# A change to a kernel

A Trainium2 kernel in Tile for eight cores. Each change is traced through the code before it is run; then its result is given, and at the end why.

## The inputs

From the reference program:

~~~python
kernel_name = 'mk_adaln_d1_jaxref_r8_6d157e'
~~~

The reference program's inputs, by name, type and shape, before any split over the cores:

~~~text
L0_attn_x: bfloat16 [2, 1024, 128]
L0_attn_Wk: bfloat16 [128, 128]
L0_attn_Wq: bfloat16 [128, 128]
L0_attn_Wv: bfloat16 [128, 128]
L0_attn_Wo: bfloat16 [128, 128]
L0_attn_bo: bfloat16 [128]
L0_attn_kln_w: bfloat16 [8]
L0_attn_kln_b: bfloat16 [8]
L0_attn_qln_w: bfloat16 [8]
L0_attn_qln_b: bfloat16 [8]
L0_ffn_router_w: bfloat16 [128, 8]
L0_ffn_w1: bfloat16 [8, 128, 512]
L0_ffn_b1: bfloat16 [8, 512]
L0_ffn_w2: bfloat16 [8, 512, 128]
L0_ffn_b2: bfloat16 [8, 128]
L0_c: bfloat16 [2, 128]
L0_wmod: bfloat16 [128, 768]
~~~

## The kernel

This version passes the check below.

~~~python
import numpy as np
import ml_dtypes
import concourse.bass as bass
import concourse.tile as tile
from concourse import mybir
from concourse.kernels.custom_comms.mesh import tile_mesh_allgather_device
F32 = mybir.dt.float32
BF = mybir.dt.bfloat16
U32 = mybir.dt.uint32
ACT = mybir.ActivationFunctionType
OP = mybir.AluOpType
AX = mybir.AxisListType
ENG = mybir.EngineType
GROUPS = [list(range(8))]
P = 128
EPS = 1e-5
ACT_EXPERTS = ((5, 7), (0, 2, 4, 6))
def input_shard_spec():
    return {
        "L0_attn_x": ("core_a", None, None),
        "L0_c": ("core_a", None),
    }
def _const_table():
    p = np.arange(P)
    ident = np.eye(P)
    cen = ident - (p[:, None] // 8 == p[None, :] // 8) / 8.0
    blk8 = (p[:, None] // 8 == p[None, :] // 8) / 8.0
    strict = (p[:, None] < p[None, :]) * 1.0
    hm = (p[:, None] // 8 == np.arange(16)[None, :]) * 1.0
    io = np.broadcast_to(np.arange(8.0)[None, :], (P, 8))
    sel = np.array([[0.0 if q % 8 in s else 1.0 for s in ACT_EXPERTS] for q in p])
    return np.concatenate([ident, cen, blk8, strict, hm, io, sel], 1).astype(ml_dtypes.bfloat16)
def _core_table():
    out = np.zeros((8, P, P + 24))
    k = np.arange(P)
    m = np.arange(32)
    for pid in range(8):
        b, j = pid // 4, pid % 4
        out[pid, :32, :P] = np.where(k[None, :] <= 4 * m[:, None] + j, 0.0, -1.0e30)
        for r in range(8):
            rb, rj = r // 4, r % 4
            out[pid, :, P + r] = rb == b
            out[pid, :, P + 8 + r] = rb == b and rj <= j
            out[pid, :, P + 16 + r] = rb < b
    return out.astype(ml_dtypes.bfloat16)
def kernel(tc: tile.TileContext, ins: dict, outs: list) -> None:
    nc = tc.nc
    x = ins["L0_attn_x"]
    out = outs[0]
    pid = nc.partition_id()
    j = pid % 4
    ctab = nc.inline_tensor(_const_table(), name="ctab")
    ptab = nc.inline_tensor(_core_table(), name="ptab")
    with (
        tc.tile_pool(name="cst", bufs=1) as cst,
        tc.tile_pool(name="wk", bufs=2) as wk,
        tc.tile_pool(name="pp", bufs=4) as pp,
        tc.tile_pool(name="sc", bufs=2, space=bass.MemoryType.PSUM) as scp,
        tc.tile_pool(name="nd", bufs=1, space=bass.MemoryType.PSUM) as ndp,
        tc.tile_pool(name="mm", bufs=3, space=bass.MemoryType.PSUM) as mmp,
    ):
        xa = cst.tile([P, 8, P], BF, name="xa")
        x3 = x[0].rearrange("(k p) d -> p k d", p=P)
        cT = cst.tile([P, 1], BF, name="cT")
        ct = cst.tile([P, 4 * P + 26], BF, name="ct")
        wmod = cst.tile([P, 6 * P], BF, name="wmod")
        wkq = cst.tile([P, 2, P], BF, name="wkq")
        wv = cst.tile([P, P], BF, name="wv")
        nc.sync.dma_start(xa[:, 0:2, :], x3[:, 0:2, :])
        nc.scalar.dma_start(xa[:, 2:4, :], x3[:, 2:4, :])
        nc.scalar.dma_start(cT[:], ins["L0_c"][:, :].rearrange("a d -> d a"))
        nc.sync.dma_start(ct[:], ctab[:, :])
        nc.sync.dma_start(wmod[:, 0 : 2 * P], ins["L0_wmod"][:, 0 : 2 * P])
        nc.sync.dma_start(wkq[:, 0, :], ins["L0_attn_Wk"][:, :])
        nc.sync.dma_start(wkq[:, 1, :], ins["L0_attn_Wq"][:, :])
        nc.sync.dma_start(xa[:, 4:8, :], x3[:, 4:8, :])
        nc.sync.dma_start(wv[:], ins["L0_attn_Wv"][:, :])
        nc.sync.dma_start(wmod[:, 2 * P : 6 * P], ins["L0_wmod"][:, 2 * P : 6 * P])
        ident = ct[:, 0:P]
        cen = ct[:, P : 2 * P]
        blk8 = ct[:, 2 * P : 3 * P]
        strict = ct[:, 3 * P : 4 * P]
        hmask = ct[:, 4 * P : 4 * P + 16]
        eidx = ct[:, 4 * P + 16 : 4 * P + 24]
        esel = ct[:, 4 * P + 24 : 4 * P + 26]
        lnw = cst.tile([P, 4], BF, name="lnw")
        for i, n in enumerate(["L0_attn_kln_w", "L0_attn_qln_w", "L0_attn_qln_b"]):
            src = ins[n][:]
            nc.gpsimd.dma_start(
                lnw[:, i : i + 1],
                bass.AP(tensor=src.tensor, offset=src.offset, ap=[[0, 16], [1, 8], [1, 1]]),
            )
        pt = cst.tile([P, P + 24], BF, name="pt")
        nc.sync.dma_start(pt[:], ptab[bass.ds(pid, 1), :, :].rearrange("a p f -> (a p) f"))
        cmask = pt[:, 0:P]
        wo = cst.tile([P, P], BF, name="wo")
        nc.sync.dma_start(wo[:], ins["L0_attn_Wo"][:, :])
        bo = cst.tile([P, P], BF, name="bo")
        nc.sync.dma_start(bo[:], ins["L0_attn_bo"][:].partition_broadcast(P))
        xq = cst.tile([P, 2, P], BF, name="xq")
        nc.sync.dma_start(
            xq[:].unsqueeze(2),
            x[0].rearrange("(q p j) d -> p q j d", q=2, j=4)[:, :, bass.ds(j, 1), :],
        )
        rw = cst.tile([P, 8], BF, name="rw")
        nc.sync.dma_start(rw[:], ins["L0_ffn_router_w"][:, :])
        b1n = cst.tile([P, 512], BF, name="b1n")
        nc.gpsimd.memset(b1n[:], 0.0)
        nc.sync.dma_start(b1n[0:8, :], ins["L0_ffn_b1"][:, :])
        b2t = cst.tile([P, P], BF, name="b2t")
        nc.gpsimd.memset(b2t[:], 0.0)
        nc.sync.dma_start(b2t[0:8, :], ins["L0_ffn_b2"][:, :])
        w1 = cst.tile([P, 8, 512], BF, name="w1")
        w2 = cst.tile([P, 8, 4, P], BF, name="w2")
        for e in range(0, 8, 2):
            nc.sync.dma_start(w1[:, e : e + 2, :], ins["L0_ffn_w1"][e : e + 2].rearrange("e d f -> d e f"))
            nc.sync.dma_start(
                w2[:, e : e + 2], ins["L0_ffn_w2"][e : e + 2].rearrange("e (p t) d -> p e t d", t=4)
            )
        w1v = w1[:].rearrange("p e (f t) -> p e t f", t=4)
        order = tc.manual_schedule(engines={ENG.PE, ENG.Activation, ENG.DVE, ENG.Pool})
        order.__enter__()
        nc.scalar.preload_act_table_set("natural_log_exp_and_others")
        wz = cst.tile([P, P], BF, name="wz")
        nc.vector.memset(wz[:], 0.0)
        def warm(k):
            wp = mmp.tile([P, P], F32, tag="mm", name="wp")
            for _ in range(4 * k):
                nc.tensor.matmul(wp[:], wz[:], wz[:], start=True, stop=True)
        epsc = cst.tile([P, 1], F32, name="epsc")
        nc.vector.memset(epsc[:], EPS)
        nhalf = cst.tile([P, 4], F32, name="nhalf")
        nc.vector.memset(nhalf[:], -0.5)
        c01 = cst.tile([P, 2, 2], F32, name="c01")
        nc.vector.memset(c01[:, :, 0:1], 0.0)
        nc.vector.memset(c01[:, :, 1:2], 1.0)
        vx = cst.tile([P, 8, 16, 9], BF, name="vx")
        nc.vector.memset(vx[:, :, :, 8:9], 1.0)
        pbd = cst.tile([P, 3, 2, 8, P], BF, name="pbd")
        for i in range(3):
            nc.vector.memset(pbd[:, i, :, :, 0 : 32 * (i + 1)], 0.0)
        ones = cst.tile([P, P], BF, name="ones")
        nc.gpsimd.memset(ones[:], 1.0)
        hmx = cst.tile([P, 16, P], BF, name="hmx")
        for hh in range(2):
            nc.gpsimd.tensor_copy(
                hmx[:, 8 * hh : 8 * hh + 8], hmask[:, 8 * hh : 8 * hh + 8].unsqueeze(2).to_broadcast([P, 8, P])
            )
        qsc = cst.tile([P, 2], F32, name="qsc")
        kws = wk.tile([P, 1], F32, name="kws")
        nc.gpsimd.tensor_scalar(kws[:], lnw[:, 0:1], 8.0 ** -0.5, None, OP.mult)
        nc.gpsimd.tensor_tensor(qsc[:], lnw[:, 1:3], kws[:].to_broadcast([P, 2]), OP.mult)
        es = cst.tile([P, 2], F32, name="es")
        idf = cst.tile([P, P], F32, name="idf")
        nc.gpsimd.tensor_copy(es[:], esel)
        nc.gpsimd.tensor_copy(idf[:], ident)
        st = wk.tile([P, 8, 6], F32, name="st")
        mv = wk.tile([P, 8, 2], F32, name="mv")
        rs = wk.tile([P, 8], F32, name="rs")
        xn = cst.tile([P, 8, P], BF, name="xn")
        hT = cst.tile([P, 8, P], BF, name="hT")
        def ln_stats(hf):
            for kt in range(4 * hf, 4 * hf + 4):
                nc.vector.bn_stats(st[:, kt, :], xa[:, kt, :])
            for kt in range(4 * hf, 4 * hf + 4):
                nc.vector.bn_aggr(mv[:, kt, :], st[:, kt, :])
        def ln_rs(hf):
            ks = slice(4 * hf, 4 * hf + 4)
            nc.gpsimd.tensor_scalar(rs[:, ks], mv[:, ks, 1], EPS, None, OP.add)
            nc.gpsimd.tensor_tensor(rs[:, ks], rs[:, ks], nhalf[:], OP.pow)
        def ln_xn(eng, kt):
            eng.tensor_scalar(
                xn[:, kt, :], xa[:, kt, :], mv[:, kt, 0:1], rs[:, kt : kt + 1], OP.subtract, OP.mult
            )
        def ln_tp(kt, tp):
            nc.tensor.transpose(tp[:, kt % 4, :], xn[:, kt, :], ident)
        def ln_h(k0, k1, tp):
            nc.vector.tensor_scalar(
                hT[:, k0:k1, :], tp[:, k0 % 4 : k0 % 4 + k1 - k0, :], mc[:, 1:2], mc[:, 0:1], OP.mult, OP.add
            )
        se = wk.tile([P, 1], F32, name="se")
        sil = cst.tile([P, 1], BF, name="sil")
        mc = cst.tile([P, 4], F32, name="mc")
        def modulation(g):
            modc = mmp.tile([P, 2], F32, tag="mm", name="modc")
            for n in range(2):
                i = 3 * g + n
                nc.tensor.matmul(modc[:, n : n + 1], wmod[:, i * P : (i + 1) * P], sil[:], start=True, stop=True)
            nc.vector.tensor_tensor(mc[:, 2 * g : 2 * g + 2], modc[:], c01[:, 0, :], OP.add)
        gg = cst.tile([P, 2, P], F32, name="gg")
        wog = cst.tile([P, P], BF, name="wog")
        xqg = cst.tile([P, 2, P], F32, name="xqg")
        silb = cst.tile([P, P], BF, name="silb")
        grow = []
        def gates_mm():
            grow.append(mmp.tile([P, 2, P], F32, tag="mm", name="modr"))
            for g in range(2):
                nc.tensor.matmul(
                    grow[0][:, g, :], silb[:], wmod[:, (2 + 3 * g) * P : (3 + 3 * g) * P], start=True, stop=True
                )
        def gates():
            mr = wk.tile([P, 2, P], F32, name="mr")
            nc.vector.tensor_copy(mr[:], grow[0][:])
            for g in range(2):
                sg = wk.tile([P, P], F32, name="sg")
                ab = wk.tile([P, P], F32, name="ab")
                nc.gpsimd.tensor_scalar(sg[:], mr[:, g, :], 0.0, 2.0, OP.is_ge, OP.mult)
                nc.gpsimd.tensor_scalar(sg[:], sg[:], -1.0, None, OP.add)
                nc.gpsimd.tensor_tensor(ab[:], sg[:], mr[:, g, :], OP.mult)
                nc.gpsimd.tensor_scalar(ab[:], ab[:], 0.25, None, OP.max)
                nc.gpsimd.tensor_tensor(gg[:, g, :], sg[:], ab[:], OP.mult)
                if g == 0:
                    nc.gpsimd.tensor_tensor(wog[:], wo[:], gg[:, 0, :], OP.mult)
                    bog = wk.tile([P, P], F32, name="bog")
                    nc.gpsimd.tensor_tensor(bog[:], bo[:], gg[:, 0, :], OP.mult)
                    for qt in range(2):
                        nc.gpsimd.tensor_tensor(xqg[:, qt, :], xq[:, qt, :], bog[:], OP.add)
        wT = cst.tile([P, 2, P], BF, name="wT")
        wc = cst.tile([P, 2, P], BF, name="wc")
        kT = cst.tile([P, 8, P], BF, name="kT")
        qp = cst.tile([P, 2, P], BF, name="qp")
        qm = cst.tile([P, 2, 16, P], BF, name="qm")
        hTj = hT[:].rearrange("p k (m j) -> p k m j", j=4)
        class KProj:
            def __init__(self, k0, k1, pool, tag):
                self.k0, self.k1, self.n = k0, k1, (k1 - k0) * P
                self.pool, self.tag = pool, tag
            def mm(self):
                self.pt = self.pool.tile([P, 2, self.n], F32, tag=self.tag, name="kps")
                self.ps, self.vs = self.pt[:, 0, :], self.pt[:, 1, :]
                nc.tensor.matmul(
                    self.ps[:],
                    wc[:, 0, :],
                    hT[:, self.k0 : self.k1, :].rearrange("p a b -> p (a b)"),
                    start=True,
                    stop=True,
                )
            def sq(self):
                self.sqt = wk.tile([P, self.n], BF, tag="sq", name="sq")
                nc.scalar.activation(self.sqt[:], self.ps[:], ACT.Square)
            def var(self):
                nc.tensor.matmul(self.vs[:], blk8, self.sqt[:], start=True, stop=True)
            def ln(self):
                self.rk = wk.tile([P, self.n], F32, tag="rk", name="rk")
                nc.scalar.activation(self.rk[:], self.vs[:], ACT.Ln, bias=epsc[:])
            def exp(self):
                nc.scalar.activation(self.rk[:], self.rk[:], ACT.Exp, scale=-0.5)
            def mul(self):
                nc.vector.tensor_tensor(
                    kT[:, self.k0 : self.k1, :].rearrange("p a b -> p (a b)"), self.ps[:], self.rk[:], OP.mult
                )
        class QProj(KProj):
            def __init__(self, qt):
                KProj.__init__(self, 0, 1, mmp, "mm")
                self.qt = qt
            def mm(self):
                self.pt = mmp.tile([P, 2, P], F32, tag="mm", name="qps")
                self.ps, self.vs = self.pt[:, 0, :], self.pt[:, 1, :]
                nc.tensor.matmul(
                    self.ps[:].rearrange("p (a b c) -> p a b c", b=32, c=1),
                    wc[:, 1, :],
                    hTj[:, 4 * self.qt : 4 * self.qt + 4, :, bass.ds(j, 1)],
                    start=True,
                    stop=True,
                )
            def mul(self):
                self.qh = wk.tile([P, P], F32, name="qh")
                nc.vector.tensor_tensor(self.qh[:], self.ps[:], self.rk[:], OP.mult)
            def aff(self):
                nc.vector.tensor_scalar(qp[:, self.qt, :], self.qh[:], qsc[:, 0:1], qsc[:, 1:2], OP.mult, OP.add)
        def mask_q(qt, h0, h1, eng=nc.vector):
            eng.tensor_tensor(
                qm[:, qt, h0:h1, :],
                qp[:, qt, :].unsqueeze(1).to_broadcast([P, h1 - h0, P]),
                hmx[:, h0:h1, :],
                OP.mult,
            )
        class VProj:
            def __init__(self, hf):
                self.hf = hf
            def mm(self):
                pool, tag = (scp, "sc") if self.hf == 0 else (mmp, "mm")
                self.ps = pool.tile([P, 4, P], F32, tag=tag, name="vps")
                for kt in range(4):
                    nc.tensor.matmul(self.ps[:, kt, :], hT[:, 4 * self.hf + kt, :], wv[:], start=True, stop=True)
            def ev(self, act):
                k = 4 * self.hf
                o = vx[:, k : k + 4, :, 0:8].rearrange("p k h i -> p (k h) i")
                i = self.ps[:].rearrange("p k (h i) -> p (k h) i", i=8)
                if act:
                    nc.scalar.activation(o, i, ACT.Copy)
                else:
                    nc.vector.tensor_copy(o, i)
        nd = ndp.tile([P, 2, 16, 9], F32, name="nd")
        units = [(qt, hh, kt) for qt in range(2) for hh in range(2) for kt in range(4 * qt + 4)]
        spt = {}
        ppt = {}
        def scores(u, c):
            qt, hh, kt = units[u]
            m0 = max(0, 32 * (kt - 4 * qt))
            if u == 0:
                spt[u, c] = mmp.tile([P, 4, P], F32, tag="mm", name="s0")[:]
            elif c == 0:
                s = scp.tile([P, 8, P], F32, tag="sc", name="s")
                spt[u, 0], spt[u, 1] = s[:, 0:4], s[:, 4:8]
                spt[u] = s
            nc.tensor.matmul(
                spt[u, c][:, :, m0:P],
                kT[:, kt, :],
                qm[:, qt, 8 * hh + 4 * c : 8 * hh + 4 * c + 4, m0:P],
                start=True,
                stop=kt < 4 * qt,
                skip_group_check=True,
            )
            if kt >= 4 * qt:
                nc.tensor.matmul(
                    spt[u, c][:, :, m0 : m0 + 32],
                    cmask,
                    ident[:, 0:32].unsqueeze(1).to_broadcast([P, 4, 32]),
                    start=False,
                    stop=True,
                    skip_group_check=True,
                )
        def expo(u):
            qt, hh, kt = units[u]
            i = kt - 4 * qt
            m0 = max(0, 32 * i)
            if i <= 0:
                pb = pp.tile([P, 8, P], BF, tag="pb", name="pb")[:]
            else:
                pb = pbd[:, i - 1, hh]
            if u == 0:
                for c in range(2):
                    nc.scalar.activation(pb[:, 4 * c : 4 * c + 4, :], spt[u, c], ACT.Exp)
            else:
                nc.scalar.activation(pb[:, :, m0:P], spt.pop(u)[:, :, m0:P], ACT.Exp)
            ppt[u] = pb
        def av(u):
            qt, hh, kt = units[u]
            pb = ppt.pop(u)
            for h in range(8):
                nc.tensor.matmul(
                    nd[:, qt, 8 * hh + h, :],
                    pb[:, h, :],
                    vx[:, kt, 8 * hh + h, :],
                    start=(hh, kt, h) == (0, 0, 0),
                    stop=(hh, kt, h) == (1, 4 * qt + 3, 7),
                    skip_group_check=True,
                )
        x1 = cst.tile([P, 2, P], F32, name="x1")
        h2T = cst.tile([P, 2, P], BF, name="h2T")
        em = cst.tile([P, 2, 8], BF, name="em")
        em32 = cst.tile([P, 2, 8], F32, name="em32")
        emp = cst.tile([P, 2, P], BF, name="emp")
        nc.gpsimd.memset(emp[:], 0.0)
        gk = cst.tile([P, 2], F32, name="gk")
        acc = cst.tile([P, 2, P], F32, name="acc")
        class Post:
            def __init__(self, qt):
                self.qt = qt
            def norm(self):
                rd = wk.tile([P, 16], F32, name="rd")
                nc.vector.reciprocal(rd[:], nd[:, self.qt, :, 8])
                self.o = wk.tile([P, 16, 8], BF, name="o")
                nc.vector.tensor_tensor(
                    self.o[:], nd[:, self.qt, :, 0:8], rd[:].unsqueeze(2).to_broadcast([P, 16, 8]), OP.mult
                )
            def tr(self):
                otp = mmp.tile([P, P], BF, tag="mm", name="otp")
                nc.tensor.transpose(otp[:], self.o[:].rearrange("p h i -> p (h i)"), ident)
                self.oT = wk.tile([P, P], BF, name="oT")
                nc.vector.tensor_copy(self.oT[:], otp[:])
            def wo(self):
                op = mmp.tile([P, P], F32, tag="mm", name="op")
                nc.tensor.matmul(op[:], self.oT[:], wog[:], start=True, stop=True)
                xr = x1[:, self.qt, :]
                nc.vector.tensor_tensor(xr, op[:], xqg[:, self.qt, :], OP.add)
                s2 = wk.tile([P, 6], F32, name="s2")
                self.m2 = wk.tile([P, 2], F32, name="m2")
                nc.vector.bn_stats(s2[:], xr)
                nc.vector.bn_aggr(self.m2[:], s2[:])
            def ln(self):
                self.r2 = wk.tile([P, 1], F32, name="r2")
                nc.gpsimd.tensor_scalar(self.r2[:], self.m2[:, 1:2], EPS, None, OP.add)
                nc.gpsimd.tensor_tensor(self.r2[:], self.r2[:], nhalf[:, 0:1], OP.pow)
            def hn(self):
                self.h = wk.tile([P, P], BF, name="hn")
                nc.vector.tensor_scalar(
                    self.h[:], x1[:, self.qt, :], self.m2[:, 0:1], self.r2[:], OP.subtract, OP.mult
                )
            def tr2(self):
                tp = mmp.tile([P, P], BF, tag="mm", name="tp2")
                nc.tensor.transpose(tp[:], self.h[:], ident)
                nc.vector.tensor_scalar(h2T[:, self.qt, :], tp[:], mc[:, 3:4], mc[:, 2:3], OP.mult, OP.add)
        class Route:
            def __init__(self, qt):
                self.qt = qt
            def mm(self):
                self.lg = mmp.tile([P, 8], F32, tag="mm", name="lg")
                nc.tensor.matmul(self.lg[:], h2T[:, self.qt, :], rw[:], start=True, stop=True)
            def pick(self):
                qt = self.qt
                self.ls = wk.tile([P, 8], F32, name="ls")
                nc.vector.tensor_copy(self.ls[:], self.lg[:])
                mx = wk.tile([P, 8], F32, name="mx")
                nc.vector.max(mx[:], self.ls[:])
                ix = wk.tile([P, 8], U32, name="ix")
                nc.vector.max_index(ix[:], mx[:], self.ls[:])
                self.nmx = wk.tile([P, 1], F32, name="nmx")
                nc.vector.tensor_scalar(self.nmx[:], mx[:, 0:1], -1.0, None, OP.mult)
                ixf = wk.tile([P, 1], F32, name="ixf")
                nc.vector.tensor_copy(ixf[:], ix[:, 0:1])
                nc.vector.tensor_scalar(em[:, qt, :], eidx, ixf[:], None, OP.is_equal)
                nc.gpsimd.tensor_copy(emp[:, qt, 0:8], em[:, qt, :])
                nc.gpsimd.tensor_copy(em32[:, qt, :], em[:, qt, :])
            def gate(self):
                ex = wk.tile([P, 8], F32, name="ex")
                sm = wk.tile([P, 1], F32, name="sm")
                nc.scalar.activation(ex[:], self.ls[:], ACT.Exp, bias=self.nmx[:], accum_out=sm[:])
                nc.vector.reciprocal(gk[:, self.qt : self.qt + 1], sm[:])
            def bias(self):
                etp = mmp.tile([P, P], BF, tag="mm", name="etp")
                nc.tensor.transpose(etp[:], emp[:, self.qt, :], ident)
                self.eT = wk.tile([P, P], BF, name="eT")
                nc.vector.tensor_copy(self.eT[:], etp[:])
            def bias2(self):
                yb = mmp.tile([P, P], F32, tag="mm", name="yb")
                nc.tensor.matmul(yb[:], self.eT[:], cb[:, self.qt, :], start=True, stop=True)
                self.yb = wk.tile([P, P], F32, name="ybs")
                nc.scalar.activation(self.yb[:], yb[:], ACT.Copy)
        rk_in = cst.tile([P, 8, P], BF, name="rk_in")
        rk_row = cst.tile([P, 8, P], BF, name="rk_row")
        rk_all = cst.tile([P, 8, P], BF, name="rk_all")
        def rank_weights():
            def bc(k):
                return pt[:, P + 8 * k : P + 8 * k + 8].unsqueeze(2).to_broadcast([P, 8, P])
            on, ii = (t.unsqueeze(1).to_broadcast([P, 8, P]) for t in (strict, ident))
            nc.gpsimd.tensor_tensor(rk_in[:], on, bc(0), OP.mult)
            nc.gpsimd.tensor_tensor(rk_all[:], ii, bc(1), OP.mult)
            nc.gpsimd.tensor_tensor(rk_in[:], rk_in[:], rk_all[:], OP.add)
            nc.gpsimd.tensor_copy(rk_row[:], bc(0))
            nc.gpsimd.tensor_copy(rk_all[:], bc(2))
        b1t = cst.tile([P, 8, 4], BF, name="b1t")
        b1f = cst.tile([P, 8, 4], F32, name="b1f")
        nb1 = cst.tile([P, 8, 4], F32, name="nb1")
        cb = cst.tile([P, 2, P], BF, name="cb")
        bsb = cst.tile([P, P], F32, name="bsb")
        nc.gpsimd.memset(bsb[:], 0.0)
        def bias_in():
            btp0 = mmp.tile([P, 4, P], BF, tag="mm", name="btp0")
            for t in range(4):
                nc.tensor.transpose(btp0[:, t, :], b1n[:].rearrange("e (f t) -> e t f", t=4)[:, t, :], ident)
            nc.vector.tensor_copy(b1t[:].rearrange("p e t -> p t e"), btp0[:, :, 0:8])
            nc.gpsimd.tensor_scalar(nb1[:], b1t[:], -1.0, None, OP.mult)
            nc.gpsimd.tensor_copy(b1f[:], b1t[:])
        def bias_mid(k):
            bps = mmp.tile([P, 2], F32, tag="mm", name="bps")
            for e in (2 * k, 2 * k + 1):
                for f in range(4):
                    nc.tensor.matmul(
                        bps[:, e % 2 : e % 2 + 1], w2[:, e, f, :], b1t[:, e, f : f + 1], start=f == 0, stop=f == 3
                    )
            nc.vector.tensor_copy(bsb[:, 2 * k : 2 * k + 2], bps[:])
        def bias_out():
            btp = mmp.tile([P, P], F32, tag="mm", name="btp")
            nc.tensor.transpose(btp[:], bsb[:], idf[:])
            for qt in range(2):
                nc.vector.scalar_tensor_tensor(cb[:, qt, :], btp[:], es[:, qt : qt + 1], b2t[:], OP.mult, OP.add)
        hps = {}
        def moe_up(qt, e):
            act = e in ACT_EXPERTS[qt]
            pool, tag = (mmp, "mm") if qt == 0 and e < 5 else (scp, "sc")
            hp = pool.tile([P, 4, P], F32, tag=tag, name="hp")
            h1 = wk.tile([P, 4, P], BF, name="h1", bufs=4)
            for f in range(4):
                nc.tensor.matmul(hp[:, f, :], w1v[:, e, f, :], h2T[:, qt, :], start=True, stop=True)
            if act:
                for f in range(4):
                    nc.scalar.activation(h1[:, f, :], hp[:, f, :], ACT.Relu, bias=b1f[:, e, f : f + 1])
            else:
                nc.vector.tensor_tensor(
                    h1[:], hp[:], nb1[:, e, :].unsqueeze(2).to_broadcast([P, 4, P]), OP.max
                )
            hps[qt, e] = h1
        def moe_down(qt, e):
            h1 = hps.pop((qt, e))
            yp = mmp.tile([P, P], F32, tag="mm", name="yp")
            for f in range(4):
                nc.tensor.matmul(yp[:], h1[:, f, :], w2[:, e, f, :], start=f == 0, stop=f == 3)
            if e == 0:
                nc.vector.tensor_scalar(acc[:, qt, :], yp[:], em32[:, qt, e : e + 1], None, OP.mult)
            else:
                nc.vector.scalar_tensor_tensor(
                    acc[:, qt, :], yp[:], em32[:, qt, e : e + 1], acc[:, qt, :], OP.mult, OP.add
                )
        q0, q1 = QProj(0), QProj(1)
        ka, kb = KProj(0, 2, mmp, "mm"), KProj(2, 4, scp, "sc")
        kc, kd = KProj(4, 6, mmp, "mm"), KProj(6, 8, mmp, "mm")
        v0, v1 = VProj(0), VProj(1)
        warm(8)
        nc.scalar.activation(se[:], cT[:], ACT.Exp, scale=-1.0)
        ln_stats(0)
        ln_rs(0)
        nc.vector.tensor_scalar(se[:], se[:], 1.0, None, OP.add)
        nc.vector.reciprocal(se[:], se[:])
        nc.vector.tensor_tensor(sil[:], se[:], cT[:], OP.mult)
        ln_xn(nc.vector, 0)
        modulation(0)
        wtp = scp.tile([P, 2, P], BF, tag="sc", name="wtp")
        for a in range(2):
            nc.tensor.transpose(wtp[:, a, :], wkq[:, a, :], ident)
        nc.scalar.activation(wT[:], wtp[:], ACT.Copy)
        tpa = mmp.tile([P, 4, P], BF, tag="mm", name="tpa")
        tpb = mmp.tile([P, 4, P], BF, tag="mm", name="tpb")
        warm(1)
        ln_tp(0, tpa)
        ln_xn(nc.vector, 1)
        ln_tp(1, tpa)
        ln_xn(nc.vector, 2)
        wcp = scp.tile([P, 2, P], F32, tag="sc", name="wcp")
        for a in range(2):
            nc.tensor.matmul(wcp[:, a, :], wT[:, a, :], cen, start=True, stop=True)
        nc.scalar.activation(wc[:], wcp[:], ACT.Copy)
        ln_tp(2, tpb)
        ln_h(0, 2, tpa)
        ln_xn(nc.vector, 3)
        warm(1)
        ln_tp(3, tpb)
        ln_h(2, 4, tpb)
        nc.vector.tensor_copy(silb[:], sil[:].to_broadcast([P, P]))
        warm(1)
        ka.mm()
        q0.mm()
        kb.mm()
        v0.mm()
        ka.sq()
        q0.sq()
        ka.var()
        q0.var()
        warm(5)
        ln_stats(1)
        v0.ev(False)
        ka.ln()
        q0.ln()
        ka.exp()
        q0.exp()
        ln_rs(1)
        kb.sq()
        kb.var()
        warm(2)
        ka.mul()
        q0.mul()
        ln_xn(nc.vector, 4)
        q0.aff()
        ln_xn(nc.vector, 5)
        mask_q(0, 0, 4)
        mask_q(0, 4, 8)
        mask_q(0, 8, 16, nc.gpsimd)
        kb.ln()
        kb.exp()
        scores(0, 0)
        scores(0, 1)
        kb.mul()
        ln_xn(nc.vector, 6)
        ln_xn(nc.vector, 7)
        scores(1, 0)
        scores(1, 1)
        tp1 = mmp.tile([P, 4, P], BF, tag="mm", name="tp1")
        for kt in range(4, 8):
            ln_tp(kt, tp1)
        ln_h(4, 8, tp1)
        p0, p1, r0, r1 = Post(0), Post(1), Route(0), Route(1)
        todo = {
            0: [],
            1: [q1.mm],
            2: [q1.sq, q1.var],
            3: [q1.ln, q1.exp, q1.mul, q1.aff, gates_mm],
            4: [lambda: mask_q(1, 0, 8), gates, v1.mm, lambda: modulation(1)],
            5: [lambda: v1.ev(False), kc.mm, bias_in],
            6: [kc.sq, lambda: mask_q(1, 8, 16, nc.gpsimd), kd.mm],
            7: [kc.var, lambda: bias_mid(0)],
            8: [kc.ln, kc.exp, kc.mul, kd.sq, p0.norm, lambda: bias_mid(1)],
            9: [kd.var, p0.tr, lambda: bias_mid(2)],
            10: [kd.ln, kd.exp, kd.mul, p0.wo, p0.ln, lambda: bias_mid(3)],
            11: [p0.hn, bias_out],
            12: [p0.tr2],
            13: [r0.mm, r0.pick, rank_weights],
            15: [r0.bias],
            16: [r0.gate],
            17: [r0.bias2],
        }
        up_at = {13: 0, 14: 1, 16: 2, 17: 3, 19: 4}
        dn_at = {15: [0], 16: [1], 17: [2], 18: [3], 21: [4]}
        n = len(units)
        for u in range(n):
            if u >= 1 and u + 1 < n:
                scores(u + 1, 0)
                scores(u + 1, 1)
            expo(u)
            if u >= 1:
                av(u - 1)
            for f in todo.get(u, []):
                f()
            for e in dn_at.get(u, []):
                moe_down(0, e)
            if u in up_at:
                moe_up(0, up_at[u])
        moe_up(0, 5)
        av(n - 1)
        p1.norm()
        moe_up(0, 6)
        p1.tr()
        moe_down(0, 5)
        moe_up(0, 7)
        p1.wo()
        p1.ln()
        moe_down(0, 6)
        p1.hn()
        warm(2)
        p1.tr2()
        moe_down(0, 7)
        r1.mm()
        moe_up(1, 0)
        moe_up(1, 1)
        r1.pick()
        eall = cst.tile([P, 8, 16], BF, name="eall")
        tile_mesh_allgather_device(
            tc, eall[:], em[:].rearrange("p q e -> p (q e)"), "R p f -> S p R f", replica_groups=GROUPS
        )
        yq = cst.tile([P, 2, P], BF, name="yq")
        yall = cst.tile([P, 2, 8, P], BF, name="yall")
        ov = out.rearrange("b (q p j) d -> q p b (j d)", q=2, j=4)
        ranks = []
        g2 = wk.tile([P, 2], F32, name="g2")
        gx = cst.tile([P, 2, P], F32, name="gx")
        xb = cst.tile([P, 2, P], F32, name="xb")
        def rank_mm():
            pps = mmp.tile([P, 2, 8], F32, tag="mm", name="pps")
            ranks.append(pps)
            every = pps[:].rearrange("p q e -> p (q e)")
            mm = [(every, rk_in[:, r, :], eall[:, r, :]) for r in range(8)]
            mm += [
                (pps[:], rk_all[:, r, :], eall[:, r, 8 * i : 8 * i + 8].unsqueeze(1).to_broadcast([P, 2, 8]))
                for r in range(4)
                for i in range(2)
            ]
            mm += [(pps[:, 1, :], rk_row[:, r, :], eall[:, r, 0:8]) for r in range(8)]
            for i, (o, w, v) in enumerate(mm):
                nc.tensor.matmul(o, w, v, start=i == 0, stop=i == len(mm) - 1, skip_group_check=True)
        def keep(q, route):
            pj = wk.tile([P, 8], F32, name="pj")
            pos = wk.tile([P, 1], F32, name="pos")
            nc.vector.scalar_tensor_tensor(
                pj[:], ranks[0][:, q, :], 1.0, em32[:, q, :], OP.mult, OP.mult, accum_out=pos[:]
            )
            nc.vector.tensor_scalar(g2[:, q : q + 1], pos[:], 256.5, gk[:, q : q + 1], OP.is_le, OP.mult)
            nc.gpsimd.tensor_scalar(gx[:, q, :], gg[:, 1, :], g2[:, q : q + 1], None, OP.mult)
            nc.gpsimd.tensor_tensor(xb[:, q, :], route.yb[:], gx[:, q, :], OP.mult)
            nc.gpsimd.tensor_tensor(xb[:, q, :], xb[:, q, :], x1[:, q, :], OP.add)
        def finish(q, eng):
            yt = wk.tile([P, P], F32, name="yt")
            eng.tensor_tensor(yt[:], acc[:, q, :], gx[:, q, :], OP.mult)
            eng.tensor_tensor(yq[:, q, :], yt[:], xb[:, q, :], OP.add)
            tile_mesh_allgather_device(tc, yall[:, q], yq[:, q, :], "R p f -> S p R f", replica_groups=GROUPS)
            nc.sync.dma_start(ov[q], yall[:, q].rearrange("p (b j) d -> p b (j d)", b=2))
        for e in range(2, 10):
            if e < 8:
                moe_up(1, e)
            moe_down(1, e - 2)
            if e == 2:
                r1.bias()
                r1.gate()
            if e == 3:
                r1.bias2()
            if e == 5:
                rank_mm()
                keep(0, r0)
                keep(1, r1)
                finish(0, nc.gpsimd)
        finish(1, nc.vector)
        order.__exit__(None, None, None)
~~~

## The check

Each version is built for the chip and then run in the instruction-level simulator with its race detector on. The run must end, and the outputs must be finite and agree with the reference within bounds. A version can fail by a data race, a semaphore race, a deadlock, NaN or inf, wrong values, a read of memory that it has not written, or a refusal by the build. The simulator fills memory that was never written with NaN and refuses most reads of bytes that still belong to an earlier tile. Tile gives a tile its slot at its first write; tiles of one tag take their slots in the order in which the code first writes them, while other ready work may be reordered; a deadlock over slots is found when the kernel is built.

## Change 1, to the kernel above

~~~diff
--- before.py
+++ after.py
@@ -129,7 +129,7 @@
                 nc.tensor.matmul(wp[:], wz[:], wz[:], start=True, stop=True)
         epsc = cst.tile([P, 1], F32, name="epsc")
         nc.vector.memset(epsc[:], EPS)
-        nhalf = cst.tile([P, 4], F32, name="nhalf")
+        nhalf = cst.tile([P, 1], F32, name="nhalf")
         nc.vector.memset(nhalf[:], -0.5)
         c01 = cst.tile([P, 2, 2], F32, name="c01")
         nc.vector.memset(c01[:, :, 0:1], 0.0)
@@ -166,8 +166,8 @@
                 nc.vector.bn_aggr(mv[:, kt, :], st[:, kt, :])
         def ln_rs(hf):
             ks = slice(4 * hf, 4 * hf + 4)
-            nc.gpsimd.tensor_scalar(rs[:, ks], mv[:, ks, 1], EPS, None, OP.add)
-            nc.gpsimd.tensor_tensor(rs[:, ks], rs[:, ks], nhalf[:], OP.pow)
+            nc.scalar.activation(rs[:, ks], mv[:, ks, 1], ACT.Ln, bias=epsc[:])
+            nc.scalar.activation(rs[:, ks], rs[:, ks], ACT.Exp, scale=-0.5)
         def ln_xn(eng, kt):
             eng.tensor_scalar(
                 xn[:, kt, :], xa[:, kt, :], mv[:, kt, 0:1], rs[:, kt : kt + 1], OP.subtract, OP.mult
@@ -199,22 +199,16 @@
                     grow[0][:, g, :], silb[:], wmod[:, (2 + 3 * g) * P : (3 + 3 * g) * P], start=True, stop=True
                 )
         def gates():
-            mr = wk.tile([P, 2, P], F32, name="mr")
-            nc.vector.tensor_copy(mr[:], grow[0][:])
-            for g in range(2):
-                sg = wk.tile([P, P], F32, name="sg")
-                ab = wk.tile([P, P], F32, name="ab")
-                nc.gpsimd.tensor_scalar(sg[:], mr[:, g, :], 0.0, 2.0, OP.is_ge, OP.mult)
-                nc.gpsimd.tensor_scalar(sg[:], sg[:], -1.0, None, OP.add)
-                nc.gpsimd.tensor_tensor(ab[:], sg[:], mr[:, g, :], OP.mult)
-                nc.gpsimd.tensor_scalar(ab[:], ab[:], 0.25, None, OP.max)
-                nc.gpsimd.tensor_tensor(gg[:, g, :], sg[:], ab[:], OP.mult)
-                if g == 0:
-                    nc.gpsimd.tensor_tensor(wog[:], wo[:], gg[:, 0, :], OP.mult)
-                    bog = wk.tile([P, P], F32, name="bog")
-                    nc.gpsimd.tensor_tensor(bog[:], bo[:], gg[:, 0, :], OP.mult)
-                    for qt in range(2):
-                        nc.gpsimd.tensor_tensor(xqg[:, qt, :], xq[:, qt, :], bog[:], OP.add)
+            h = wk.tile([P, 2, P], F32, name="h")
+            ab = wk.tile([P, 2, P], F32, name="ab")
+            nc.vector.tensor_scalar(h[:], grow[0][:], 0.0, 0.5, OP.is_ge, OP.subtract)
+            nc.vector.scalar_tensor_tensor(ab[:], h[:], 4.0, grow[0][:], OP.mult, OP.mult)
+            nc.vector.scalar_tensor_tensor(gg[:], ab[:], 0.5, h[:], OP.max, OP.mult)
+            nc.gpsimd.tensor_tensor(wog[:], wo[:], gg[:, 0, :], OP.mult)
+            bog = wk.tile([P, P], F32, name="bog")
+            nc.gpsimd.tensor_tensor(bog[:], bo[:], gg[:, 0, :], OP.mult)
+            for qt in range(2):
+                nc.gpsimd.tensor_tensor(xqg[:, qt, :], xq[:, qt, :], bog[:], OP.add)
         wT = cst.tile([P, 2, P], BF, name="wT")
         wc = cst.tile([P, 2, P], BF, name="wc")
         kT = cst.tile([P, 8, P], BF, name="kT")
@@ -349,7 +343,6 @@
                 )
         x1 = cst.tile([P, 2, P], F32, name="x1")
         h2T = cst.tile([P, 2, P], BF, name="h2T")
-        em = cst.tile([P, 2, 8], BF, name="em")
         em32 = cst.tile([P, 2, 8], F32, name="em32")
         emp = cst.tile([P, 2, P], BF, name="emp")
         nc.gpsimd.memset(emp[:], 0.0)
@@ -381,8 +374,12 @@
                 nc.vector.bn_aggr(self.m2[:], s2[:])
             def ln(self):
                 self.r2 = wk.tile([P, 1], F32, name="r2")
-                nc.gpsimd.tensor_scalar(self.r2[:], self.m2[:, 1:2], EPS, None, OP.add)
-                nc.gpsimd.tensor_tensor(self.r2[:], self.r2[:], nhalf[:, 0:1], OP.pow)
+                if self.qt == 0:
+                    nc.gpsimd.tensor_scalar(self.r2[:], self.m2[:, 1:2], EPS, None, OP.add)
+                    nc.gpsimd.tensor_tensor(self.r2[:], self.r2[:], nhalf[:], OP.pow)
+                else:
+                    nc.scalar.activation(self.r2[:], self.m2[:, 1:2], ACT.Ln, bias=epsc[:])
+                    nc.scalar.activation(self.r2[:], self.r2[:], ACT.Exp, scale=-0.5)
             def hn(self):
                 self.h = wk.tile([P, P], BF, name="hn")
                 nc.vector.tensor_scalar(
@@ -400,23 +397,20 @@
                 nc.tensor.matmul(self.lg[:], h2T[:, self.qt, :], rw[:], start=True, stop=True)
             def pick(self):
                 qt = self.qt
-                self.ls = wk.tile([P, 8], F32, name="ls")
-                nc.vector.tensor_copy(self.ls[:], self.lg[:])
-                mx = wk.tile([P, 8], F32, name="mx")
-                nc.vector.max(mx[:], self.ls[:])
+                self.mx = wk.tile([P, 8], F32, name="mx")
+                nc.vector.max(self.mx[:], self.lg[:])
                 ix = wk.tile([P, 8], U32, name="ix")
-                nc.vector.max_index(ix[:], mx[:], self.ls[:])
-                self.nmx = wk.tile([P, 1], F32, name="nmx")
-                nc.vector.tensor_scalar(self.nmx[:], mx[:, 0:1], -1.0, None, OP.mult)
+                nc.vector.max_index(ix[:], self.mx[:], self.lg[:])
                 ixf = wk.tile([P, 1], F32, name="ixf")
                 nc.vector.tensor_copy(ixf[:], ix[:, 0:1])
-                nc.vector.tensor_scalar(em[:, qt, :], eidx, ixf[:], None, OP.is_equal)
-                nc.gpsimd.tensor_copy(emp[:, qt, 0:8], em[:, qt, :])
-                nc.gpsimd.tensor_copy(em32[:, qt, :], em[:, qt, :])
+                nc.vector.tensor_scalar(emp[:, qt, 0:8], eidx, ixf[:], None, OP.is_equal)
+                nc.gpsimd.tensor_copy(em32[:, qt, :], emp[:, qt, 0:8])
+                self.nmx = wk.tile([P, 1], F32, name="nmx")
+                nc.gpsimd.tensor_scalar(self.nmx[:], self.mx[:, 0:1], -1.0, None, OP.mult)
             def gate(self):
                 ex = wk.tile([P, 8], F32, name="ex")
                 sm = wk.tile([P, 1], F32, name="sm")
-                nc.scalar.activation(ex[:], self.ls[:], ACT.Exp, bias=self.nmx[:], accum_out=sm[:])
+                nc.scalar.activation(ex[:], self.lg[:], ACT.Exp, bias=self.nmx[:], accum_out=sm[:])
                 nc.vector.reciprocal(gk[:, self.qt : self.qt + 1], sm[:])
             def bias(self):
                 etp = mmp.tile([P, P], BF, tag="mm", name="etp")
@@ -426,8 +420,7 @@
             def bias2(self):
                 yb = mmp.tile([P, P], F32, tag="mm", name="yb")
                 nc.tensor.matmul(yb[:], self.eT[:], cb[:, self.qt, :], start=True, stop=True)
-                self.yb = wk.tile([P, P], F32, name="ybs")
-                nc.scalar.activation(self.yb[:], yb[:], ACT.Copy)
+                nc.scalar.activation(acc[:, self.qt, :], yb[:], ACT.Copy)
         rk_in = cst.tile([P, 8, P], BF, name="rk_in")
         rk_row = cst.tile([P, 8, P], BF, name="rk_row")
         rk_all = cst.tile([P, 8, P], BF, name="rk_all")
@@ -466,14 +459,17 @@
             nc.tensor.transpose(btp[:], bsb[:], idf[:])
             for qt in range(2):
                 nc.vector.scalar_tensor_tensor(cb[:, qt, :], btp[:], es[:, qt : qt + 1], b2t[:], OP.mult, OP.add)
-        hps = {}
+        hps, yps, hpp = {}, {}, {}
         def moe_up(qt, e):
-            act = e in ACT_EXPERTS[qt]
-            pool, tag = (mmp, "mm") if qt == 0 and e < 5 else (scp, "sc")
+            pool, tag = (mmp, "mm") if (qt == 0 and e < 5) or (qt == 1 and e == 2) else (scp, "sc")
             hp = pool.tile([P, 4, P], F32, tag=tag, name="hp")
             h1 = wk.tile([P, 4, P], BF, name="h1", bufs=4)
             for f in range(4):
                 nc.tensor.matmul(hp[:, f, :], w1v[:, e, f, :], h2T[:, qt, :], start=True, stop=True)
+            hpp[qt, e] = hp, h1
+        def moe_relu(qt, e):
+            act = e in ACT_EXPERTS[qt]
+            hp, h1 = hpp.pop((qt, e))
             if act:
                 for f in range(4):
                     nc.scalar.activation(h1[:, f, :], hp[:, f, :], ACT.Relu, bias=b1f[:, e, f : f + 1])
@@ -487,12 +483,11 @@
             yp = mmp.tile([P, P], F32, tag="mm", name="yp")
             for f in range(4):
                 nc.tensor.matmul(yp[:], h1[:, f, :], w2[:, e, f, :], start=f == 0, stop=f == 3)
-            if e == 0:
-                nc.vector.tensor_scalar(acc[:, qt, :], yp[:], em32[:, qt, e : e + 1], None, OP.mult)
-            else:
-                nc.vector.scalar_tensor_tensor(
-                    acc[:, qt, :], yp[:], em32[:, qt, e : e + 1], acc[:, qt, :], OP.mult, OP.add
-                )
+            yps[qt, e] = yp
+        def moe_acc(qt, e):
+            nc.vector.scalar_tensor_tensor(
+                acc[:, qt, :], yps.pop((qt, e))[:], em32[:, qt, e : e + 1], acc[:, qt, :], OP.mult, OP.add
+            )
         q0, q1 = QProj(0), QProj(1)
         ka, kb = KProj(0, 2, mmp, "mm"), KProj(2, 4, scp, "sc")
         kc, kd = KProj(4, 6, mmp, "mm"), KProj(6, 8, mmp, "mm")
@@ -544,8 +539,9 @@
         q0.ln()
         ka.exp()
         q0.exp()
-        ln_rs(1)
+        nc.scalar.activation(rs[:, 4:8], mv[:, 4:8, 1], ACT.Ln, bias=epsc[:])
         kb.sq()
+        nc.scalar.activation(rs[:, 4:8], rs[:, 4:8], ACT.Exp, scale=-0.5)
         kb.var()
         warm(2)
         ka.mul()
@@ -579,18 +575,23 @@
             5: [lambda: v1.ev(False), kc.mm, bias_in],
             6: [kc.sq, lambda: mask_q(1, 8, 16, nc.gpsimd), kd.mm],
             7: [kc.var, lambda: bias_mid(0)],
-            8: [kc.ln, kc.exp, kc.mul, kd.sq, p0.norm, lambda: bias_mid(1)],
-            9: [kd.var, p0.tr, lambda: bias_mid(2)],
-            10: [kd.ln, kd.exp, kd.mul, p0.wo, p0.ln, lambda: bias_mid(3)],
-            11: [p0.hn, bias_out],
-            12: [p0.tr2],
+            8: [kc.ln, kc.exp, kc.mul, kd.sq, p0.norm],
+            9: [kd.var, p0.tr, lambda: bias_mid(1)],
+            10: [kd.ln, kd.exp, kd.mul, p0.wo, p0.ln, lambda: bias_mid(2)],
+            11: [p0.hn, lambda: bias_mid(3)],
+            12: [p0.tr2, bias_out],
             13: [r0.mm, r0.pick, rank_weights],
             15: [r0.bias],
             16: [r0.gate],
             17: [r0.bias2],
         }
-        up_at = {13: 0, 14: 1, 16: 2, 17: 3, 19: 4}
-        dn_at = {15: [0], 16: [1], 17: [2], 18: [3], 21: [4]}
+        up = lambda e: [lambda: moe_up(0, e), lambda: moe_relu(0, e)]
+        dn = lambda e: [lambda: moe_down(0, e), lambda: moe_acc(0, e)]
+        for u, fs in {
+            13: up(0), 14: up(1), 16: [lambda: moe_down(0, 0)] + up(2), 17: [lambda: moe_acc(0, 0)] + dn(1) + up(3),
+            18: dn(2), 19: dn(3) + up(4), 21: dn(4),
+        }.items():
+            todo.setdefault(u, []).extend(fs)
         n = len(units)
         for u in range(n):
             if u >= 1 and u + 1 < n:
@@ -601,81 +602,102 @@
                 av(u - 1)
             for f in todo.get(u, []):
                 f()
-            for e in dn_at.get(u, []):
-                moe_down(0, e)
-            if u in up_at:
-                moe_up(0, up_at[u])
         moe_up(0, 5)
         av(n - 1)
+        moe_relu(0, 5)
         p1.norm()
         moe_up(0, 6)
         p1.tr()
-        moe_down(0, 5)
-        moe_up(0, 7)
+        moe_relu(0, 6)
         p1.wo()
         p1.ln()
+        moe_up(0, 7)
+        moe_relu(0, 7)
+        moe_down(0, 5)
+        moe_acc(0, 5)
         moe_down(0, 6)
         p1.hn()
-        warm(2)
         p1.tr2()
+        moe_acc(0, 6)
         moe_down(0, 7)
         r1.mm()
         moe_up(1, 0)
         moe_up(1, 1)
+        moe_up(1, 2)
         r1.pick()
-        eall = cst.tile([P, 8, 16], BF, name="eall")
-        tile_mesh_allgather_device(
-            tc, eall[:], em[:].rearrange("p q e -> p (q e)"), "R p f -> S p R f", replica_groups=GROUPS
-        )
+        moe_relu(1, 0)
+        r1.gate()
+        moe_relu(1, 1)
+        eall = cst.tile([P, 8, 2, 8], BF, name="eall")
+        tile_mesh_allgather_device(tc, eall[:], emp[:, :, 0:8], "R p q e -> S p R q e", replica_groups=GROUPS)
         yq = cst.tile([P, 2, P], BF, name="yq")
         yall = cst.tile([P, 2, 8, P], BF, name="yall")
         ov = out.rearrange("b (q p j) d -> q p b (j d)", q=2, j=4)
         ranks = []
         g2 = wk.tile([P, 2], F32, name="g2")
-        gx = cst.tile([P, 2, P], F32, name="gx")
-        xb = cst.tile([P, 2, P], F32, name="xb")
         def rank_mm():
             pps = mmp.tile([P, 2, 8], F32, tag="mm", name="pps")
             ranks.append(pps)
-            every = pps[:].rearrange("p q e -> p (q e)")
-            mm = [(every, rk_in[:, r, :], eall[:, r, :]) for r in range(8)]
+            mm = [(pps[:], rk_in[:, r, :], eall[:, r]) for r in range(8)]
             mm += [
-                (pps[:], rk_all[:, r, :], eall[:, r, 8 * i : 8 * i + 8].unsqueeze(1).to_broadcast([P, 2, 8]))
+                (pps[:], rk_all[:, r, :], eall[:, r, i : i + 1, :].to_broadcast([P, 2, 8]))
                 for r in range(4)
                 for i in range(2)
             ]
-            mm += [(pps[:, 1, :], rk_row[:, r, :], eall[:, r, 0:8]) for r in range(8)]
+            mm += [(pps[:, 1, :], rk_row[:, r, :], eall[:, r, 0, :]) for r in range(8)]
             for i, (o, w, v) in enumerate(mm):
                 nc.tensor.matmul(o, w, v, start=i == 0, stop=i == len(mm) - 1, skip_group_check=True)
-        def keep(q, route):
+        def keep(q):
             pj = wk.tile([P, 8], F32, name="pj")
             pos = wk.tile([P, 1], F32, name="pos")
             nc.vector.scalar_tensor_tensor(
                 pj[:], ranks[0][:, q, :], 1.0, em32[:, q, :], OP.mult, OP.mult, accum_out=pos[:]
             )
             nc.vector.tensor_scalar(g2[:, q : q + 1], pos[:], 256.5, gk[:, q : q + 1], OP.is_le, OP.mult)
-            nc.gpsimd.tensor_scalar(gx[:, q, :], gg[:, 1, :], g2[:, q : q + 1], None, OP.mult)
-            nc.gpsimd.tensor_tensor(xb[:, q, :], route.yb[:], gx[:, q, :], OP.mult)
-            nc.gpsimd.tensor_tensor(xb[:, q, :], xb[:, q, :], x1[:, q, :], OP.add)
-        def finish(q, eng):
+        def finish(q):
             yt = wk.tile([P, P], F32, name="yt")
-            eng.tensor_tensor(yt[:], acc[:, q, :], gx[:, q, :], OP.mult)
-            eng.tensor_tensor(yq[:, q, :], yt[:], xb[:, q, :], OP.add)
+            if q == 0:
+                nc.gpsimd.tensor_scalar(yt[:], acc[:, q, :], g2[:, q : q + 1], None, OP.mult)
+                nc.gpsimd.tensor_tensor(yt[:], yt[:], gg[:, 1, :], OP.mult)
+                nc.gpsimd.tensor_tensor(yq[:, q, :], yt[:], x1[:, q, :], OP.add)
+            else:
+                nc.vector.scalar_tensor_tensor(yt[:], acc[:, q, :], g2[:, q : q + 1], gg[:, 1, :], OP.mult, OP.mult)
+                nc.vector.tensor_tensor(yq[:, q, :], yt[:], x1[:, q, :], OP.add)
             tile_mesh_allgather_device(tc, yall[:, q], yq[:, q, :], "R p f -> S p R f", replica_groups=GROUPS)
             nc.sync.dma_start(ov[q], yall[:, q].rearrange("p (b j) d -> p b (j d)", b=2))
-        for e in range(2, 10):
-            if e < 8:
-                moe_up(1, e)
-            moe_down(1, e - 2)
-            if e == 2:
-                r1.bias()
-                r1.gate()
-            if e == 3:
-                r1.bias2()
-            if e == 5:
-                rank_mm()
-                keep(0, r0)
-                keep(1, r1)
-                finish(0, nc.gpsimd)
-        finish(1, nc.vector)
+        moe_acc(0, 7)
+        moe_down(1, 0)
+        r1.bias()
+        moe_relu(1, 2)
+        moe_up(1, 3)
+        moe_relu(1, 3)
+        moe_down(1, 1)
+        r1.bias2()
+        moe_up(1, 4)
+        moe_acc(1, 0)
+        moe_relu(1, 4)
+        moe_acc(1, 1)
+        moe_down(1, 2)
+        moe_up(1, 5)
+        moe_relu(1, 5)
+        moe_acc(1, 2)
+        moe_down(1, 3)
+        moe_up(1, 6)
+        moe_relu(1, 6)
+        moe_acc(1, 3)
+        rank_mm()
+        moe_down(1, 4)
+        moe_up(1, 7)
+        moe_relu(1, 7)
+        keep(0)
+        keep(1)
+        finish(0)
+        moe_acc(1, 4)
+        moe_down(1, 5)
+        moe_acc(1, 5)
+        moe_down(1, 6)
+        moe_acc(1, 6)
+        moe_down(1, 7)
+        moe_acc(1, 7)
+        finish(1)
         order.__exit__(None, None, None)
~~~

### Trace

1. The hunks, in diff order.
 - `nhalf` shrinks from [P,4] to [P,1].
 - `ln_rs` moves from Pool to ACT `Ln`/`Exp`.
 - `gates` becomes three DVE ops reading `grow[0]` in PSUM; tags `mr` and `sg` go, `h` comes, and `ab` becomes [P,2,P].
 - `em` is removed; `Post.ln` uses ACT for qt 1.
 - `Route.pick` and `gate` read `lg` in PSUM; one-hots go straight to `emp`; `nmx` moves to Pool.
 - `bias2` writes `acc`.
 - `moe_up`/`moe_relu` and `moe_down`/`moe_acc` are split; (1,2) goes to tag `mm`.
 - The second `ln_rs(1)` becomes two inline ACT ops.
 - `bias_mid` and `bias_out` move later; `todo` absorbs the expert steps.
 - The tail is rewritten; `eall` becomes [P,8,2,8] with a 4-D gather; `gx` and `xb` vanish.

2. `nhalf`: who still reads it? Only `tensor_tensor(self.r2[:], self.r2[:], nhalf[:], OP.pow)` for qt 0, [P,1] on both sides. No [:,0:4] reader is left.

3. `ln_rs` on ACT. `Ln(mv + eps)` then `Exp(-0.5·)` gives (var+eps)^-0.5. `epsc` is memset before. Both functions are in the preloaded `natural_log_exp_and_others`, which the Trainium skill lists as holding exp and ln together. For the second half, ACT waits on `ln_stats(1)`, which DVE runs from `xa` without needing ACT output; `kb.sq` and `kb.var` merely come later. `ln_xn(nc.vector, 4)` follows both writes in program order, so Tile adds the wait.

4. `gates` numbers. m=0.1: h=0.5, ab=0.2, max(0.2,0.5)·0.5=0.25. m=-0.6: h=-0.5, ab=1.2, result -0.6. The old code gives sign·max(|m|,0.25), the same. Legality: each instruction has one PSUM tensor input (`grow[0]`) at most, with `h` in SBUF; the third has none. Pool's readers touch only SBUF `gg`. `grow` stays live from u=3 to u=4, as before.

5. `pick`. `max` and `max_index` read `lg` from PSUM with `mx` in SBUF: one PSUM tensor. `emp[:, qt, 0:8]` is written by DVE after Pool's memset of `emp`; both are tracked accesses. Could ACT's `gate` collide with DVE reading the same bank of `lg`? `gate` needs `nmx`, which Pool computes after `em32` in its manual order, and `em32` needs `emp`, which follows `max_index`. So the last DVE read is ordered before the ACT read. Remaining names: `em` has no reader left, `self.ls` none, `route` none.

6. `acc` seeding. The first `moe_acc` now adds to `acc`; who writes it first? Qt 0: `r0.bias2` at u=17, listed before the appended `moe_acc(0, 0)`. Qt 1: `r1.bias2()` precedes `moe_acc(1, 0)`. `cb` comes from `bias_out` at u=12, whose four `bias_mid` calls end at u=11. Output: (acc+yb)·g2·gg+x1, equal to the old acc·gx + yb·gx + x1.

7. Closures and dicts. `up(e)` and `dn(e)` bind e per call. Key 18 is created by `setdefault`; 13, 16 and 17 extend lists. At u=16: gate, down 0, up/relu 2. At u=17: bias2, acc 0, down/acc 1, up/relu 3.

8. `mm` slots (three) in the loop. u=13: `lg`, `hp0`; u=14: `hp1`; u=15: `etp`, with `lg` held until `gate` at u=16. `hp0` is freed by its DVE relu at u=13, so `etp` has a slot. Even waiting for `gate` closes no cycle: `expo(16)` needs `scores(16)`, issued on PE at u=15 before `etp`. u=16: `yp0`, `hp2`. u=17: `yb` while `yp0` is held; `hp2` is released by its relu and `lg` by `gate`. u=8 to 12: `kc` is freed by `kc.mul` at 8; `kd` alone is held to 10 while `otp`, `bps` and `op` cycle in two slots.

9. Tail, `sc` (two slots). hp5 takes the slot after `expo(22)`, hp6 after `expo(23)`, hp7 after relu 5. (1,0) follows relu(0,6), (1,1) relu(0,7), (1,3) relu(1,0), (1,4) relu(1,1), (1,5) relu(1,3), (1,6) relu(1,4), (1,7) relu(1,5). Each releasing relu stands earlier in the code.

10. Tail, `mm`. `yp6` is freed by `moe_acc(0, 6)`. Then `yp7`, `lg`, `hp(1,2)` fill all three. `yp(1,0)` follows `moe_acc(0, 7)`; `etp` can take `lg`'s slot after `gate`. Next come `yp(1,1)` and `yb`, while `yp(1,0)` waits for `acc(1,0)`, which itself needs `bias2`. Is that a cycle? Strict rotation would hand `yb` the slot of `yp(1,0)` and lock. Live then are `yp(1,0)` and `yp(1,1)`; the third of the slots, from `etp` (eT copy) or `hp(1,2)` (`moe_relu(1, 2)`), is free before `yb`.

11. Does allocation rotate? In the passing code kc(5), btp0, kd(6), `bps`(7) would by rotation make `bps` wait on `kc.mul`, which DVE orders after the `bps` copy: a build deadlock. That version builds, so a free slot is taken and step 10 has no cycle.

12. Later: `yp(1,2)` follows acc(1,1); `pps` follows acc(1,3); `yp(1,4)` sits beside `pps`; `keep(1)` frees `pps` before `yp(1,5)`. Three slots suffice.

13. `h1` (four slots, first written at relu). 5, 6 and 7 live together; downs 5 to 7 run before relu(1,0). Before relu(1,3), `moe_down(1, 0)` is issued. Relu order equals `moe_up` order per tag.

14. Cross-engine waits in the tail. ACT: relu(0,5), p1.ln, relu(0,7), relu(1,0), gate, relu(1,2), bias2. PE reaches `yb` after down(1,1), needing DVE relu(1,1), which is earlier on DVE than acc(1,0). No loop.

15. Gather and ranks. Source [P,2,8] strided in `emp`, destination [P,8,2,8], pattern `"R p q e -> S p R q e"` consistent in shape. The helper's body is not printed. `eall[:, r]` is [P,2,8], matching `pps[:]`; `eall[:, r, i : i + 1, :]` is [P,1,8] broadcast to [P,2,8]; the row form is [P,8]. The values equal the old ones.

16. `finish(0)` on Pool uses `acc`, `g2`, `gg`, `x1`, all SBUF. `finish(1)` has one pointer scalar and SBUF tensors at partition 0. Space shrinks.

17. No fault followed through. The riskiest new access is the `yb` slot in the tail, closed by `moe_relu(1, 2)` and the eT copy preceding `r1.bias2()`; the unseen gather helper with a strided 4-D pattern remains a smaller doubt. The forecast is that the version passes.

Verdict before the run: it passes the check (chance of passing: 80 in 100).

### Result

The version passed the check.

## Why change 1 passed

A near version deadlocked:

~~~text
concourse.bass_interp.DeadlockException: Deadlock detected!
Tile yb_1100 (needed by I-1101, InstMatmult from kernel.py::422) is waiting for a slot of tag 'mm' of pool 'mm' (bufs=3); all of that tag's slots are held by lg_1028, yp_1075, yp_1095.
If the tiles on a line above must be live at the same time, raise bufs= for their tag or give some of them another tag.
Core 0, ins I-1102, InstActivation from kernel.py::423 deadlocked waiting for instruction I-1101, InstMatmult from kernel.py::422 to complete in instruction I-1102
Core 0, ins I-1105, InstMatmult from kernel.py::468 deadlocked waiting for instruction I-1101, InstMatmult from kernel.py::422 to start in instruction I-1105
[cut]
~~~

From that version to this one:

~~~diff
--- before.py
+++ after.py
@@ -627,4 +627,5 @@
         r1.pick()
         moe_relu(1, 0)
+        r1.gate()
         moe_relu(1, 1)
         eall = cst.tile([P, 8, 2, 8], BF, name="eall")
@@ -680,5 +681,4 @@
         moe_up(1, 5)
         moe_relu(1, 5)
-        r1.gate()
         moe_acc(1, 2)
         moe_down(1, 3)
~~~

The easiest place to break is the `mm` tag in the tail. The change makes `gate` read PSUM directly (`nc.scalar.activation(ex[:], self.lg[:], ACT.Exp, ...)`), so `lg` keeps its slot until `gate` has run; the old kernel freed it with the `ls` copy in `pick`. Before `r1.bias2()` the tail also opens `yp(1,0)` and `yp(1,1)`, and neither can close until `bias2` has written `acc[:, 1, :]`, which `moe_acc(1, 0)` adds to.

The passing order puts `r1.gate()` between `moe_relu(1, 0)` and `moe_relu(1, 1)`. ACT, held to program order by `manual_schedule`, therefore frees `lg` before it reaches `bias2`. With `hp(1,2)` and `etp` released too, two slots are held and `yb` takes the third.

The near version placed `r1.gate()` after `moe_relu(1, 5)`. Its message states that `yb_1100` waits while `lg_1028`, `yp_1075` and `yp_1095` hold all three slots; the two `yp` are likely experts 0 and 1. ACT instruction I-1102, from the line after I-1101's and so likely `bias2`'s copy, waits for matmul I-1101, and `gate` stood behind it. Nothing could free a slot. The slot count comes from the code and the message.

On a chip. No chip run of this version is shown, and a pass in the simulator leaves that open.

The trace in hindsight. The forecast was right. Steps 10 and 14 decided it: the three-slot count with "`etp` can take `lg`'s slot after `gate`", and ACT's order "relu(1,0), gate, relu(1,2), bias2". Step 17 is false where it says the slot is "closed by `moe_relu(1, 2)` and the eT copy": the near version kept both before `bias2` and deadlocked; the early `r1.gate()` is also required. Step 1 is false three times: "three DVE ops reading `grow[0]`", since the third reads only `ab` and `h`, as step 4 says; "`bias_mid` and `bias_out` move later", since `bias_mid(0)` stays at u=7, and "the second `ln_rs(1)`", since there is one such call. The recounts in steps 8, 9, 12 and 13 hold. Step 15 rested on the unprinted gather helper; the pass settles that doubt for the simulator only. Step 11's inference of free-slot allocation agrees with the message, which lists the holders.

To carry over. When a change lets a late instruction read a PSUM tile directly instead of an SBUF copy, count that tile as live until the late read, and check that this read precedes, on its in-order engine, any instruction that depends on one waiting for a slot of the same tag.
